# A change to a kernel

A Trainium2 kernel in Tile for eight cores. Each change is traced through the code before it is run; then its result is given, and at the end why.

## The inputs

From the reference program:

~~~python
kernel_name = 'mk_flamingo_gated_d1_seqx_r8_0db9f5'
~~~

The reference program's inputs, by name, type and shape, before any split over the cores:

~~~text
x: bfloat16 [32, 64, 512]
ctx_4096: bfloat16 [32, 64, 512]
g_xattn: bfloat16 [1]
g_ffn: bfloat16 [1]
L0_xattn_Wq: bfloat16 [512, 4096]
L0_xattn_Wk: bfloat16 [512, 512]
L0_xattn_Wv: bfloat16 [512, 512]
L0_xattn_Wo: bfloat16 [4096, 512]
L0_ffn_router_w: bfloat16 [512, 16]
L0_ffn_router_b: bfloat16 [16]
L0_ffn_router_bias: bfloat16 [16]
L0_ffn_ew1: bfloat16 [16, 512, 128]
L0_ffn_eb1: bfloat16 [16, 128]
L0_ffn_ew2: bfloat16 [16, 512, 128]
L0_ffn_eb2: bfloat16 [16, 128]
L0_ffn_ew3: bfloat16 [16, 128, 512]
L0_ffn_eb3: bfloat16 [16, 512]
L0_ffn_sw1: bfloat16 [512, 256]
L0_ffn_sb1: bfloat16 [256]
L0_ffn_sw2: bfloat16 [512, 256]
L0_ffn_sb2: bfloat16 [256]
L0_ffn_sw3: bfloat16 [256, 512]
L0_ffn_sb3: bfloat16 [512]
~~~

## The kernel

This version passes the check below.

~~~python
import math
from concourse import bass, mybir
from concourse.libnrt import (
    PhysicalAddress,
    get_dma_mask_from_physical,
    logical_to_physical_core_id,
)
from concourse.masks import make_identity
BF = mybir.dt.bfloat16
F32 = mybir.dt.float32
ALU = mybir.AluOpType
ACT = mybir.ActivationFunctionType
AX = mybir.AxisListType
D = 512
KT = 4
NB = 4
NG = 4
NH = 8
E = 16
EPS = 1e-5
SCALE = 1.0 / math.sqrt(128.0)
def input_shard_spec():
    ax = ("core_a", "core_b", "hbm")
    return {"x": (ax, None, None), "ctx_4096": (ax, None, None)}
def kernel(tc, ins, outs):
    nc = tc.nc
    ins = {n: v[tuple(slice(None) for _ in v.shape)] for n, v in ins.items()}
    x, ctx = ins["x"], ins["ctx_4096"]
    out = outs[0][:, :, :]
    xf = x.rearrange("(i b) s d -> i (b s) d", i=2)
    cf = ctx.rearrange("(i b) s d -> i (b s) d", i=2)
    outf = out.rearrange("(r i b) s d -> r i (b s) d", r=8, i=2)
    import contextlib
    with contextlib.ExitStack() as st:
        cp = st.enter_context(tc.sbuf_pool(name="const", bufs=1))
        wp = st.enter_context(tc.sbuf_pool(name="work", bufs=3))
        ps = st.enter_context(tc.psum_pool(name="ps", bufs=1))
        st.enter_context(tc.manual_schedule(engines={mybir.EngineType.SP}))
        nc.scalar.preload_act_table_set("exp_and_others")
        ident = cp.tile([128, 128], BF, name="ident")
        make_identity(nc, ident[:])
        mhalf = cp.tile([128, 2], F32, name="mhalf")
        nc.vector.memset(mhalf[:], -0.5)
        warm = cp.tile([128, D], BF, name="warm", tag="warm")
        nc.vector.memset(warm[:], 0.0)
        wps = ps.tile([128, D], F32, name="wps", tag="S", bufs=2)
        for _ in range(11):
            nc.tensor.matmul(wps[:], warm[:, 0:128], warm[:], start=True, stop=True)
        x_sb = cp.tile([128, 2, D], BF, name="x_sb")
        c_sb = cp.tile([128, 2, D], BF, name="c_sb")
        nc.sync.dma_start(out=x_sb[:, 0, :], in_=xf[0])
        nc.scalar.dma_start(out=x_sb[:, 1, :], in_=xf[1])
        nc.sync.dma_start(out=c_sb[:, 0, :], in_=cf[0])
        nc.scalar.dma_start(out=c_sb[:, 1, :], in_=cf[1])
        wk = cp.tile([128, KT, D], BF, name="wk", tag="wk")
        wv = cp.tile([128, KT, D], BF, name="wv")
        wq_d = ins["L0_xattn_Wq"].rearrange("(p k) n -> p k n", k=KT)
        wo_d = ins["L0_xattn_Wo"].rearrange("(g h p) n -> g p h n", g=NG, p=128)
        wqp = [cp.tile([128, 2, KT, NH * 128], BF, name=f"wq{j}", tag=f"wq{j}") for j in range(2)]
        wq = [wqp[g // 2][:, g % 2] for g in range(NG)]
        wo = [cp.tile([128, NH, D], BF, name=f"wo{g}", tag=f"wo{g}") for g in range(NG)]
        def load_q(g):
            nc.sync.dma_start(out=wq[g], in_=wq_d[:, :, g * 1024:(g + 1) * 1024])
        def load_o(g):
            nc.sync.dma_start(out=wo[g][:], in_=wo_d[g])
        nc.sync.dma_start(out=wk[:], in_=ins["L0_xattn_Wk"].rearrange("(p k) n -> p k n", k=KT))
        for z in range(2):
            nc.sync.dma_start(out=wq[0][:, :, z * 512:(z + 1) * 512], in_=wq_d[:, :, z * 512:(z + 1) * 512])
        nc.sync.dma_start(out=wv[:], in_=ins["L0_xattn_Wv"].rearrange("(p k) n -> p k n", k=KT))
        load_q(1)
        brow = cp.tile([128, 2, 128], BF, name="brow")
        nc.gpsimd.memset(brow[:], 0.0)
        nc.sync.dma_start(out=brow[0:16, 0, :], in_=ins["L0_ffn_eb1"])
        nc.sync.dma_start(out=brow[0:16, 1, :], in_=ins["L0_ffn_eb2"])
        srow = cp.tile([128, 2, 256], BF, name="srow")
        nc.gpsimd.memset(srow[:], 0.0)
        nc.sync.dma_start(out=srow[0:1, 0, :], in_=ins["L0_ffn_sb1"].unsqueeze(0))
        nc.sync.dma_start(out=srow[0:1, 1, :], in_=ins["L0_ffn_sb2"].unsqueeze(0))
        b3 = cp.tile([128, D], BF, name="b3")
        nc.gpsimd.memset(b3[:], 0.0)
        nc.sync.dma_start(out=b3[0:16, :], in_=ins["L0_ffn_eb3"])
        nc.sync.dma_start(out=b3[16:17, :], in_=ins["L0_ffn_sb3"].unsqueeze(0))
        rw = cp.tile([128, KT, E], BF, name="rw")
        nc.sync.dma_start(out=rw[:], in_=ins["L0_ffn_router_w"].rearrange("(p k) n -> p k n", k=KT))
        rbb = cp.tile([128, 2, E], BF, name="rbb")
        nc.gpsimd.memset(rbb[:], 0.0)
        nc.sync.dma_start(out=rbb[0:1, 0, :], in_=ins["L0_ffn_router_b"].unsqueeze(0))
        nc.sync.dma_start(out=rbb[:, 1, :], in_=ins["L0_ffn_router_bias"].partition_broadcast(128))
        gg = cp.tile([128, 2], BF, name="gg")
        nc.sync.dma_start(out=gg[:, 0:1], in_=ins["g_xattn"].partition_broadcast(128))
        nc.sync.dma_start(out=gg[:, 1:2], in_=ins["g_ffn"].partition_broadcast(128))
        for g in range(2, NG):
            load_q(g)
        for g in range(NG):
            load_o(g)
        sw1 = cp.tile([128, KT, 256], BF, name="sw1")
        sw2 = cp.tile([128, KT, 256], BF, name="sw2")
        sw3 = cp.tile([128, 2, D], BF, name="sw3")
        nc.sync.dma_start(out=sw1[:], in_=ins["L0_ffn_sw1"].rearrange("(p k) n -> p k n", k=KT))
        nc.sync.dma_start(out=sw2[:], in_=ins["L0_ffn_sw2"].rearrange("(p k) n -> p k n", k=KT))
        nc.sync.dma_start(out=sw3[:], in_=ins["L0_ffn_sw3"].rearrange("(a p) n -> p a n", p=128))
        ew = cp.tile([128, E, 3 * KT, 128], BF, name="ew")
        for q in range(4):
            es = slice(4 * q, 4 * q + 4)
            nc.sync.dma_start(out=ew[:, es, 0:KT, :], in_=ins["L0_ffn_ew1"][es].rearrange("e (p k) n -> p e k n", k=KT))
            nc.sync.dma_start(out=ew[:, es, KT:2 * KT, :], in_=ins["L0_ffn_ew2"][es].rearrange("e (p k) n -> p e k n", k=KT))
            nc.sync.dma_start(out=ew[:, es, 2 * KT:, :], in_=ins["L0_ffn_ew3"][es].rearrange("e p (k n) -> p e k n", k=KT))
        ewf = ew[:].rearrange("p e k n -> p (e k n)")
        NS, NX = 6, 4
        loop = [None]
        def sl_of(n):
            return bass.ds(loop[0], 1) if n == "i" else slice(n, n + 1)
        def ln_stats(srcs, tag):
            n = len(srcs)
            mv = wp.tile([128, n, 2], F32, name=f"mv{tag}")
            for i, s in enumerate(srcs):
                stt = wp.tile([128, 6], F32, name=f"bst{tag}{i}", tag="bst")
                nc.vector.bn_stats(out=stt[:], in_=s)
                nc.vector.bn_aggr(out=mv[:, i, :], in_=stt[:])
            return mv
        def ln_rstd(mv, n, tag):
            rs = wp.tile([128, n], F32, name=f"rs{tag}")
            nc.gpsimd.tensor_scalar_add(rs[:], mv[:, :, 1], EPS)
            nc.gpsimd.tensor_tensor(out=rs[:], in0=rs[:], in1=mhalf[:, 0:n], op=ALU.pow)
            return rs
        def ln_apply(src, dst, mv, rs, i):
            nc.vector.tensor_scalar(out=dst, in0=src, scalar1=mv[:, i, 0:1], scalar2=rs[:, i:i + 1], op0=ALU.subtract, op1=ALU.mult)
        hsT_all = cp.tile([128, KT, NB, 2, 64], BF, name="hsT_all")
        hsT = [hsT_all[:, :, :, z, :] for z in range(2)]
        def transpose_rows(src):
            pt = ps.tile([128, KT, 128], BF, name="pt", tag="T", bufs=2)
            sv = src.rearrange("p (c k) -> p k c", k=KT)
            for k in range(KT):
                nc.tensor.transpose(pt[:, k, :], sv[:, k, :], ident[:])
            return pt
        mvx = ln_stats([x_sb[:, i, :] for i in range(2)], "a")
        rsx = None
        for i in range(2):
            pt = transpose_rows(c_sb[:, i, :])
            (nc.scalar.copy if i == 0 else nc.vector.tensor_copy)(
                hsT[0][:, :, 2 * i:2 * i + 2], pt[:].rearrange("p k (b s) -> p k b s", b=2))
            if i == 0:
                rsx = ln_rstd(mvx, 2, "a")
        xns = []
        for i in range(2):
            xn = wp.tile([128, D], BF, name=f"xn{i}", tag="xn", bufs=2)
            ln_apply(x_sb[:, i, :], xn[:], mvx, rsx, i)
            xns.append(xn)
        for i in range(2):
            pt = transpose_rows(xns[i][:])
            (nc.vector.tensor_copy if i == 0 else nc.scalar.copy)(
                hsT[1][:, :, 2 * i:2 * i + 2], pt[:].rearrange("p k (b s) -> p k b s", b=2))
        kT = [cp.tile([128, NB, 128], BF, name=f"kT{g}") for g in range(NG)]
        vv = [cp.tile([128, D], BF, name=f"vv{b}") for b in range(NB)]
        qT = [[cp.tile([128, 2, NH, 64], BF, name=f"qT{g}_{t}", tag=f"qT{0 if (g, t) == (3, 0) else g}_{t}") for t in range(2)] for g in range(NG)]
        oT = [[cp.tile([128, NH, 128], BF, name=f"oT{g}_{t}") for t in range(2)] for g in range(NG)]
        def k_proj(g, part):
            pk = ps.tile([128, NB, 64], F32, name="pk", tag="Q", bufs=2)
            for k in range(KT):
                nc.tensor.matmul(pk[:], wk[:, k, g * 128:(g + 1) * 128], hsT[part][:, k], start=k == 0, stop=k == KT - 1)
            dst = kT[g][:, :, part * 64:part * 64 + 64]
            if g % 2 == 0:
                nc.vector.tensor_scalar_mul(dst, pk[:], SCALE)
            else:
                nc.scalar.activation(dst, pk[:], ACT.Copy, scale=SCALE)
        def v_proj(b):
            pk = ps.tile([128, D], F32, name="pk", tag="Q", bufs=2)
            for k in range(KT):
                nc.tensor.matmul(pk[:], hsT_all[:, k, b].rearrange("p z s -> p (z s)"), wv[:, k, :], start=k == 0, stop=k == KT - 1)
            nc.vector.tensor_copy(vv[b][:], pk[:])
        def q_proj(g, hp, on_dve=None, t=None):
            bs = slice(0, NB) if t is None else slice(2 * t, 2 * t + 2)
            nb = bs.stop - bs.start
            pq = ps.tile([128, 2, nb, 64], F32, name="pq", tag="Q", bufs=2)
            for hh in range(2):
                h = 2 * hp + hh
                for k in range(KT):
                    nc.tensor.matmul(pq[:, hh], wq[g][:, k, h * 128:(h + 1) * 128], hsT[1][:, k, bs], start=k == 0, stop=k == KT - 1)
            for z in ((0, 1) if t is None else (t,)):
                dst = qT[g][z][:, :, 2 * hp:2 * hp + 2, :].rearrange("p b h s -> p h b s")
                src = pq[:, :, 2 * z:2 * z + 2, :] if t is None else pq[:]
                (nc.vector.tensor_copy if (on_dve if on_dve is not None else z) else nc.scalar.copy)(dst, src)
        po = [ps.tile([128, D], F32, name=f"po{i}", tag="P", bufs=2) for i in range(2)]
        def o_proj(g, t, half):
            for h in range(4 * half, 4 * half + 4):
                nc.tensor.matmul(po[t][:], oT[g][t][:, h, :], wo[g][:, h, :], start=g == 0 and h == 0, stop=g == 3 and h == 7)
        def s_stage(g, b):
            s_ps = ps.tile([128, 4, 128], F32, name="s_ps", tag="S", bufs=2)
            for j in range(4):
                nc.tensor.matmul(s_ps[:, j, :], qT[g][b // 2][:, b % 2, 2 * j:2 * j + 2, :].rearrange("p h s -> p (h s)"), kT[g][:, b, :], start=True, stop=True)
            nm = wp.tile([128, 4], F32, name="nm", tag="nm")
            nc.vector.tensor_reduce(out=nm[:], in_=s_ps[:], axis=AX.X, op=ALU.max, negate=True)
            p_sb = wp.tile([128, 4, 128], BF, name="p_sb", tag="p_sb")
            sm = wp.tile([128, 4], F32, name="sm", tag="sm")
            for j in range(4):
                nc.scalar.activation(p_sb[:, j, :], s_ps[:, j, :], ACT.Exp, bias=nm[:, j:j + 1], scale=1.0, accum_out=sm[:, j:j + 1])
            return p_sb, sm
        def norm_stage(p_sb, sm):
            ri = wp.tile([128, 4], F32, name="ri", tag="ri")
            nc.vector.reciprocal(ri[:], sm[:])
            pn = wp.tile([128, 4, 128], BF, name="pn", tag="pn", bufs=3)
            nc.gpsimd.tensor_mul(pn[:], p_sb[:], ri[:].unsqueeze(2).to_broadcast([128, 4, 128]))
            return pn
        def t_stage(pn):
            t_ps = ps.tile([128, 4, 128], BF, name="t_ps", tag="T", bufs=2)
            for j in range(4):
                nc.tensor.transpose(t_ps[:, j, :], pn[:, j, :], ident[:])
            pT = wp.tile([128, 4, 128], BF, name="pT", tag="pT", bufs=2)
            nc.vector.tensor_copy(pT[:], t_ps[:])
            return pT
        def av_stage(g, b, pT, on_act=False):
            o_ps = ps.tile([128, NH, 64], F32, name="o_ps", tag="T", bufs=2)
            nc.tensor.matmul(o_ps[:].rearrange("p h s -> p (h s)"), vv[b][:, g * 128:(g + 1) * 128], pT[:].rearrange("p j c -> p (j c)"), start=True, stop=True)
            (nc.scalar.copy if on_act else nc.vector.tensor_copy)(oT[g][b // 2][:, :, b % 2 * 64:b % 2 * 64 + 64], o_ps[:])
        x1 = cp.tile([128, 2, D], F32, name="x1")
        xT = cp.tile([128, 2, KT, 128], BF, name="xT")
        gT = cp.tile([128, 2, 128], BF, name="gT")
        tg = cp.tile([128, 2], F32, name="tg")
        tie_i = cp.tile([128, E], mybir.dt.int32, name="tie_i")
        rbias = cp.tile([128, E], F32, name="rbias")
        g8 = cp.tile([128, 2, 8], F32, name="g8")
        gate = cp.tile([128, 2, E + 1], BF, name="gate")
        tie_f = cp.tile([128, E], F32, name="tie_f")
        keyc = cp.tile([128, E], F32, name="keyc")
        kp = cp.tile([128, 1], F32, name="kp")
        kp_i = cp.tile([128, 1], mybir.dt.int32, name="kp_i")
        ones = cp.tile([128, 128], BF, name="ones")
        mask = cp.tile([128, 2, E], BF, name="mask")
        key = cp.tile([128, 2, 2, E], F32, name="key")
        k16 = cp.tile([128, 2, E], F32, name="k16")
        offs = cp.tile([128, 2, 32], mybir.dt.int32, name="offs")
        hot = cp.tile([128, 2, E], BF, name="hot")
        def gates():
            nc.gpsimd.iota(tie_i[:], pattern=[[1, E]], base=0, channel_multiplier=0)
            nc.vector.tensor_copy(tie_f[:], tie_i[:])
            nc.vector.tensor_scalar_add(keyc[:], tie_f[:], 1.0)
            nc.gpsimd.iota(kp_i[:], pattern=[[1, 1]], base=1, channel_multiplier=1)
            nc.vector.memset(kp[:], -1.0)
            nc.vector.tensor_copy(kp[0:16, :], kp_i[0:16, :])
            nc.gpsimd.memset(gT[:], 0.0)
            nc.gpsimd.memset(ones[:], 1.0)
            nc.scalar.activation(tg[:], gg[:], ACT.Exp, scale=2.0)
            nc.vector.tensor_scalar_add(tg[:], tg[:], 1.0)
            nc.vector.reciprocal(tg[:], tg[:])
            nc.vector.tensor_scalar(out=tg[:], in0=tg[:], scalar1=-2.0, scalar2=1.0, op0=ALU.mult, op1=ALU.add)
            nc.vector.scalar_tensor_tensor(out=rbias[:], in0=tie_f[:], scalar=-5e-7, in1=rbb[:, 1, :], op0=ALU.mult, op1=ALU.add)
            nc.vector.memset(g8[:], -1e30)
            nc.vector.memset(gate[:], 1.0)
        def chain(t, hold=(0, 0)):
            nc.vector.scalar_tensor_tensor(out=x1[:, t, :], in0=po[t][:], scalar=tg[:, 0:1], in1=x_sb[:, t, :], op0=ALU.mult, op1=ALU.add)
            yield
            mv = ln_stats([x1[:, t, :]], f"b{t}")
            yield
            rs = ln_rstd(mv, 1, f"b{t}")
            yield
            xn = wp.tile([128, D], BF, name=f"xm{t}", tag="xn", bufs=2)
            ln_apply(x1[:, t, :], xn[:], mv, rs, 0)
            yield
            for _ in range(hold[0]):
                yield
            pt = transpose_rows(xn[:])
            nc.vector.tensor_copy(xT[:, t], pt[:])
            yield
            lg_ps = ps.tile([128, E], F32, name="lg_ps", tag="T", bufs=2)
            for k in range(KT):
                nc.tensor.matmul(lg_ps[:], xT[:, t, k, :], rw[:, k, :], start=k == 0, stop=False)
            nc.tensor.matmul(lg_ps[:], ones[:], rbb[:, 0, :], start=False, stop=True)
            yield
            nlm = wp.tile([128, 1], F32, name="nlm", tag="nlm")
            nc.vector.tensor_reduce(out=nlm[:], in_=lg_ps[:], axis=AX.X, op=ALU.max, negate=True)
            pe_ = wp.tile([128, E], F32, name="pe_", tag="pe_")
            pse = wp.tile([128, 1], F32, name="pse", tag="pse")
            nc.scalar.activation(pe_[:], lg_ps[:], ACT.Exp, bias=nlm[:], scale=1.0, accum_out=pse[:])
            yield
            pri = wp.tile([128, 1], F32, name="pri", tag="pri")
            nc.vector.reciprocal(pri[:], pse[:])
            yield
            sc = wp.tile([128, E], F32, name="sc", tag="sc")
            nc.vector.scalar_tensor_tensor(out=sc[:], in0=pe_[:], scalar=pri[:], in1=rbias[:], op0=ALU.mult, op1=ALU.add)
            yield
            nc.vector.tensor_reduce(out=g8[:, t, 0:4], in_=sc[:].rearrange("p (a b) -> p a b", b=4), axis=AX.X, op=ALU.max)
            yield
            gs8 = wp.tile([128, 8], F32, name="gs8", tag="gs8")
            nc.vector.max(out=gs8[:], in_=g8[:, t, :])
            yield
            msk = wp.tile([128, 4], F32, name="msk", tag="msk")
            nc.vector.tensor_scalar(out=msk[:], in0=g8[:, t, 0:4], scalar1=gs8[:, 1:2], scalar2=1.0, op0=ALU.is_ge, op1=ALU.subtract)
            yield
            mg = wp.tile([128, E], F32, name="mg", tag="mg")
            nc.vector.scalar_tensor_tensor(
                out=mg[:].rearrange("p (a b) -> p a b", b=4),
                in0=msk[:].unsqueeze(2).to_broadcast([128, 4, 4]), scalar=1e30,
                in1=sc[:].rearrange("p (a b) -> p a b", b=4), op0=ALU.mult, op1=ALU.add)
            yield
            ms8 = wp.tile([128, 8], F32, name="ms8", tag="ms8")
            nc.vector.max(out=ms8[:], in_=mg[:])
            yield
            nc.vector.tensor_scalar(out=mask[:, t, :], in0=mg[:], scalar1=ms8[:, 1:2], scalar2=None, op0=ALU.is_ge)
            yield
            for _ in range(hold[1]):
                yield
            cnt = ps.tile([128, E], F32, name="cnt", tag="T", bufs=2)
            nc.tensor.matmul(cnt[:], ones[:], mask[:, t, :], start=True, stop=True)
            yield
            nc.vector.scalar_tensor_tensor(out=key[:, t, 0, :], in0=cnt[:], scalar=0.5, in1=keyc[:], op0=ALU.is_ge, op1=ALU.mult)
            yield
            nc.vector.max(out=k16[:, t, 0:8], in_=key[:, t, 0, :])
            yield
            nc.vector.tensor_scalar(out=offs[:, t, 1:9], in0=k16[:, t, 0:8], scalar1=1.0, scalar2=1536.0, op0=ALU.max, op1=ALU.mult)
            if t == 1:
                nc.vector.tensor_tensor(out=offs[:, 1, 0:1], in0=k16[:, 0, NS:NS + 1], in1=k16[:, 1, NS:NS + 1], op=ALU.max)
            nc.vector.tensor_copy(offs[:, t, 21:22], k16[:, t, NS:NS + 1])
            yield
            nc.vector.scalar_tensor_tensor(out=gate[:, t, 0:E], in0=mg[:], scalar=ms8[:, 1:2], in1=sc[:], op0=ALU.is_ge, op1=ALU.mult)
            yield
            nc.vector.scalar_tensor_tensor(out=key[:, t, 1, :], in0=key[:, t, 0, :], scalar=k16[:, t, 7:8], in1=key[:, t, 0, :], op0=ALU.is_lt, op1=ALU.mult)
            yield
            gate_T(t)
            nc.vector.max(out=k16[:, t, 8:16], in_=key[:, t, 1, :])
            yield
            nc.vector.tensor_scalar(out=hot[:, t, :], in0=k16[:, t, :], scalar1=kp[:], scalar2=None, op0=ALU.is_equal)
            yield
            nc.vector.tensor_copy(offs[:, t, 20:21], k16[:, t, NS + NX:NS + NX + 1])
            nc.vector.tensor_scalar(out=offs[:, t, 9:1 + E], in0=k16[:, t, 8:16], scalar1=1.0, scalar2=1536.0, op0=ALU.max, op1=ALU.mult)
            yield
        def gate_T(t):
            gT_ps = ps.tile([17, 128], BF, name="gT_ps", tag="T", bufs=2)
            nc.tensor.transpose(gT_ps[:], gate[:, t, :], ident[:])
            nc.vector.tensor_copy(gT[0:17, t, :], gT_ps[:])
        nh = [0]
        def block(t, w1, w2, b1, b2, rows, gate_s, w3):
            nh[0] += 1
            hp = ps.tile([128, 2, 128], F32, name="hp", tag="QT"[nh[0] // 2 % 2], bufs=2)
            for j, (w, bb) in enumerate(((w1, b1), (w2, b2))):
                for k in range(KT):
                    nc.tensor.matmul(hp[:, j, :], w(k), xT[:, t, k, :], start=k == 0, stop=False)
                nc.tensor.matmul(hp[:, j, :], bb, rows, start=False, stop=True)
            th = wp.tile([128, 128], F32, name="th", tag="th", bufs=4)
            nc.scalar.activation(th[:], hp[:, 0, :], ACT.Tanh, scale=0.5)
            yield
            g2 = hp[:, 1, :]
            if gate_s is not None:
                g2 = wp.tile([128, 128], F32, name="g2", tag="g2", bufs=3)[:]
                nc.vector.tensor_mul(g2, hp[:, 1, :], gate_s)
                yield
            sl = wp.tile([128, 128], F32, name="sl", tag="sl", bufs=3)
            nc.vector.scalar_tensor_tensor(out=sl[:], in0=th[:], scalar=1.0, in1=hp[:, 0, :], op0=ALU.add, op1=ALU.mult)
            yield
            hh = wp.tile([128, 128], BF, name="hh", tag="hh", bufs=6)
            if gate_s is None:
                nc.vector.scalar_tensor_tensor(out=hh[:], in0=sl[:], scalar=0.5, in1=g2, op0=ALU.mult, op1=ALU.mult)
            else:
                nc.vector.tensor_mul(hh[:], sl[:], g2)
            yield (hh, w3)
        def shared_block(t, a):
            cs = slice(a * 128, a * 128 + 128)
            return block(t, lambda k: sw1[:, k, cs], lambda k: sw2[:, k, cs], srow[:, 0, cs], srow[:, 1, cs], ones[:], None, sw3[:, a, :])
        o1 = [{}, {}]
        def slot_block(t, n, gate_s):
            o = o1[t][n] - 1536
            return block(
                t,
                lambda k: ewf[:, bass.ds(o + k * 128, 128)],
                lambda k: ewf[:, bass.ds(o + (KT + k) * 128, 128)],
                brow[:, 0, :], brow[:, 1, :], hot[:, t, sl_of(n)].to_broadcast([128, 128]),
                gate_s, ewf[:, bass.ds(o + 2 * KT * 128, 512)])
        y = [None, None]
        def down(t, h, w3, first=False):
            nc.tensor.matmul(y[t][:], h, w3, start=first, stop=False)
        gsb = cp.tile([128, 2, NS, 128], BF, name="gsb", tag="wk")
        def gate_bc(t, ns, dst):
            gp = ps.tile([128, len(ns), 128], F32, name="gp", tag="S", bufs=2)
            for z, n in enumerate(ns):
                nc.tensor.matmul(gp[:, z, :], hot[:, t, sl_of(n)].to_broadcast([128, 128]), gT[:, t, :], start=True, stop=True)
            nc.scalar.activation(dst, gp[:], ACT.Copy, scale=0.5)
        def gates_bc(t):
            for i in range(0, NS, 3):
                gate_bc(t, list(range(i, i + 3)), gsb[:, t, i:i + 3, :])
        why = "offsets are built from expert indices 0..15"
        PE_ = [mybir.EngineType.PE]
        def slot_regs(t, n0, n):
            _, v = nc.values_load_multi_w_load_instructions(
                offs[0:1, t, 1 + n0:1 + n0 + n], engines=PE_, min_val=1536, max_val=16 * 1536, skip_runtime_bounds_check_because=why)
            o1[t].update(zip(range(n0, n0 + n), v))
        def one_slot(t, n, gate_s):
            *_, (h, w3) = slot_block(t, n, gate_s)
            nc.tensor.matmul(y[t][:], h[:], w3, start=False, stop=True)
        def overflow_tile(t):
            gx = wp.tile([128, NX, 128], BF, name="gx", tag="gx", bufs=1)
            ns = list(range(NS, NS + NX))
            slot_regs(t, NS, NX)
            gate_bc(t, ns, gx[:])
            for z, n in enumerate(ns):
                one_slot(t, n, gx[:, z, :])
            more = nc.values_load(offs[0:1, t, 20:21], min_val=0, max_val=16, skip_runtime_bounds_check_because=why)
            with tc.If(more > 0):
                with tc.For_i(NS + NX, E, 1) as i:
                    _, (o,) = nc.values_load_multi_w_load_instructions(
                        offs[0:1, t, bass.ds(i + 1, 1)], engines=PE_, min_val=1536, max_val=16 * 1536,
                        skip_runtime_bounds_check_because=why)
                    o1[t]["i"] = o
                    loop[0] = i
                    gs = wp.tile([128, 1, 128], BF, name="gs", tag="gs", bufs=1)
                    gate_bc(t, ["i"], gs[:])
                    one_slot(t, "i", gs[:, 0, :])
        def overflow():
            _, v = nc.values_load_multi_w_load_instructions(
                offs[0:1, 1, 0:1 + NS], min_val=0, max_val=16 * 1536, skip_runtime_bounds_check_because=why)
            o1[1] = dict(enumerate(nc.s_assert_within(r, min_val=1536, max_val=16 * 1536, skip_runtime_bounds_check_because=why) for r in v[1:]))
            with tc.If(v[0] > 0):
                for t in range(2):
                    live = nc.values_load(offs[0:1, t, 21:22], min_val=0, max_val=16, skip_runtime_bounds_check_because=why)
                    with tc.If(live > 0):
                        overflow_tile(t)
        res = [cp.tile([128, D], BF, name=f"res{t}", tag=("warm", "res1")[t]) for t in range(2)]
        rv = [cp.tile([128, 8, w], BF, name=f"rv{z}", tag=g) for z, (w, g) in enumerate(((D, "wq0"), (D // 2, "wq1"), (D // 2, "wo0")))]
        ccs = []
        def bias3(t, start=False):
            nc.tensor.matmul(y[t][:], gT[:, t, :], b3[:], start=start, stop=False)
        ready, n_down = [[], []], [0, 0]
        def down(t, final=False):
            h, w3 = ready[t].pop(0)
            nc.tensor.matmul(y[t][:], h[:], w3, start=n_down[t] == 0, stop=final)
            n_down[t] += 1
        def blk(t, b):
            g = b()
            next(g)
            if ready[t]:
                down(t)
            for r in g:
                if r is not None:
                    ready[t].append(r)
        def run(t, blocks, between, lag, last=False):
            cur = None
            def steps(g, n):
                for j, r in enumerate(g):
                    between(n, j)
                    if r is not None:
                        ready[t].append(r)
            for n, b in enumerate(blocks):
                g = b()
                next(g)
                while len(ready[t]) > lag:
                    down(t)
                if cur is not None:
                    steps(*cur)
                cur = (g, n)
            steps(*cur)
            while ready[t]:
                down(t, last and len(ready[t]) == 1)
        def open_y(t):
            y[t] = ps.tile([128, D], F32, name=f"y{t}", tag="P", bufs=2)
        def finish_res(t):
            for hs in halves[t]:
                nc.vector.scalar_tensor_tensor(out=res[t][:, hs], in0=y[t][:, hs], scalar=tg[:, 1:2], in1=x1[:, t, hs], op0=ALU.mult, op1=ALU.add)
            nc.sync.dma_start(out=outf[0, t], in_=res[t][:])
        halves = [[slice(0, D)], [slice(0, D // 2), slice(D // 2, D)]]
        def send(t):
            if t == 0:
                ccs.append(st.enter_context(tc.collective(
                    replica_groups=[list(range(8))], shared_outs=[r[:] for r in rv], sems=3)))
            cc = ccs[0]
            for arm in tc.SwitchCoreId([mybir.EngineType.Pool, mybir.EngineType.SP]):
                rank = arm.logical % 8
                if rank == 0 and t == 0:
                    cc.wait_entry_barrier(synchronizes=[r[:] for r in rv])
                if rank != 0:
                    src = arm.pa.phys
                    dst = logical_to_physical_core_id(arm.logical - rank, arm.node_id_4, trn_type="TRN2")
                    mask = get_dma_mask_from_physical(src, dst)
                    pa = PhysicalAddress.from_phys(dst)
                    es = [e for e in range(16) if mask >> e & 1][:8]
                    m = sum(1 << e for e in es)
                for z, hs in enumerate(halves[t]):
                    sem, dstt = cc.sems[t + z], rv[t + z]
                    if rank == 0:
                        cc.wait_inc(sem, 7 * 8, acquire=[dstt[:]])
                        nc.sync.dma_start(out=outf[1:8, t].rearrange("r p d -> p r d")[:, :, hs], in_=dstt[:, 1:8, :])
                    else:
                        cc.remote_dma(dstt[:, rank, :], res[t][:, hs], remote_sem=sem, pid=pa.pnc, routing_id=pa.rid, dma_engine_mask=m)
        def O(g, t):
            return [lambda h=h: o_proj(g, t, h) for h in range(2)]
        def Q(g, ps_, t=None):
            return [lambda p=p: q_proj(g, p, t=t) for p in ps_]
        def V(*bs):
            return [lambda b=b: v_proj(b) for b in bs]
        units = [(g, 2 * t + b) for t in range(2) for g in range(NG) for b in range(2)]
        npump = [(0, 0)] * 10 + [(0, 2), (1, 2), (2, 3), (3, 3), (3, 4), (2, 0)]
        SH0 = [lambda a=a: blk(0, lambda: shared_block(0, a)) for a in range(2)]
        SL0 = [lambda n=n: blk(0, lambda: slot_block(0, n, gsb[:, 0, n, :])) for n in range(NS)]
        fills = [
            (Q(1, (1, 2)), V(0)), (Q(1, (3,)), Q(2, (0,)) + V(1)),
            (Q(2, (1,)), Q(2, (2,))), (Q(2, (3,)), Q(3, (0, 1), 0)),
            (Q(3, (2, 3), 0), O(0, 0)[:1]), ([], O(0, 0)[1:]),
            ([], O(1, 0)), (V(2), []),
            ([], O(2, 0)), (V(3), []),
            ([], O(3, 0)), (Q(3, (0, 1), 1), []),
            (Q(3, (2, 3), 1), O(0, 1)[:1]), ([], O(0, 1)[1:] + SH0[:1]),
            ([], O(1, 1)[:1] + SH0[1:]), ([], O(1, 1)[1:]),
        ]
        for part in range(2):
            for g in range(NG):
                k_proj(g, part)
        for hp in range(4):
            q_proj(0, hp, hp % 2 == 1)
        q_proj(1, 0)
        pns = {}
        side = chain(0)
        for u, (g, b) in enumerate(units):
            pre, post = fills[u]
            def pump(n):
                for _ in range(n):
                    next(side, None)
            if u == 13:
                open_y(0)
            if u >= 2 and not pre:
                pT = t_stage(pns[u - 2])
            sp = s_stage(g, b)
            for f in pre:
                f()
            if u >= 2 and pre:
                pT = t_stage(pns[u - 2])
            pump(npump[u][0])
            for f in post:
                f()
            if u >= 2:
                av_stage(*units[u - 2], pT, on_act=u >= 8 and u % 2 == 0)
            pns[u] = norm_stage(*sp)
            pump(npump[u][1])
            if u == 8:
                gates()
        ET = mybir.EngineType
        with tc.manual_schedule(engines={ET.PE, ET.Activation, ET.DVE}):
            w2, w3 = O(2, 1), O(3, 1)
            pT = t_stage(pns[14])
            w2[0]()
            av_stage(*units[14], pT, on_act=True)
            pT = t_stage(pns[15])
            w2[1]()
            for _ in side:
                pass
            av_stage(*units[15], pT)
            for f in w3:
                f()
            slot_regs(0, 0, NS)
            gates_bc(0)
            bias3(0)
            c1 = chain(1)
            def pump(k):
                for _ in range(k):
                    next(c1, None)
            pump(3)
            plan = [[0, 0, 1], [0, 0, 1], [1, 1, 1], [2, 2, 2], [1, 2, 2], [2, 1, 2]]
            run(0, [lambda n=n: slot_block(0, n, gsb[:, 0, n, :]) for n in range(NS)],
                lambda n, j: pump(plan[n][j]), 1, last=True)
            open_y(1)
            run(1, [lambda a=a: shared_block(1, a) for a in range(2)], lambda n, j: pump(1), 1)
            for _ in c1:
                pass
        overflow()
        with tc.manual_schedule(engines={ET.PE, ET.Activation, ET.DVE}):
            gates_bc(1)
            finish_res(0)
            bias3(1)
        send(0)
        with tc.manual_schedule(engines={ET.PE, ET.Activation, ET.DVE}):
            run(1, [lambda n=n: slot_block(1, n, gsb[:, 1, n, :]) for n in range(NS)],
                lambda n, j: None, 1, last=True)
            finish_res(1)
        send(1)
~~~

## The check

Each version is built for the chip and then run in the instruction-level simulator with its race detector on. The run must end, and the outputs must be finite and agree with the reference within bounds. A version can fail by a data race, a semaphore race, a deadlock, NaN or inf, wrong values, a read of memory that it has not written, or a refusal by the build. The simulator fills memory that was never written with NaN and refuses most reads of bytes that still belong to an earlier tile. Tile gives a tile its slot at its first write; tiles of one tag take their slots in the order in which the code first writes them, while other ready work may be reordered; a deadlock over slots is found when the kernel is built.

## Change 1, to the kernel above

~~~diff
--- before.py
+++ after.py
@@ -208,8 +208,8 @@
             pT = wp.tile([128, 4, 128], BF, name="pT", tag="pT", bufs=2)
             nc.vector.tensor_copy(pT[:], t_ps[:])
             return pT
-        def av_stage(g, b, pT, on_act=False):
-            o_ps = ps.tile([128, NH, 64], F32, name="o_ps", tag="T", bufs=2)
+        def av_stage(g, b, pT, on_act=False, tag="T"):
+            o_ps = ps.tile([128, NH, 64], F32, name="o_ps", tag=tag, bufs=2)
             nc.tensor.matmul(o_ps[:].rearrange("p h s -> p (h s)"), vv[b][:, g * 128:(g + 1) * 128], pT[:].rearrange("p j c -> p (j c)"), start=True, stop=True)
             (nc.scalar.copy if on_act else nc.vector.tensor_copy)(oT[g][b // 2][:, :, b % 2 * 64:b % 2 * 64 + 64], o_ps[:])
         x1 = cp.tile([128, 2, D], F32, name="x1")
@@ -299,7 +299,7 @@
             yield
             for _ in range(hold[1]):
                 yield
-            cnt = ps.tile([128, E], F32, name="cnt", tag="T", bufs=2)
+            cnt = ps.tile([128, E], F32, name="cnt", tag="QT"[t], bufs=2)
             nc.tensor.matmul(cnt[:], ones[:], mask[:, t, :], start=True, stop=True)
             yield
             nc.vector.scalar_tensor_tensor(out=key[:, t, 0, :], in0=cnt[:], scalar=0.5, in1=keyc[:], op0=ALU.is_ge, op1=ALU.mult)
@@ -324,13 +324,13 @@
             nc.vector.tensor_scalar(out=offs[:, t, 9:1 + E], in0=k16[:, t, 8:16], scalar1=1.0, scalar2=1536.0, op0=ALU.max, op1=ALU.mult)
             yield
         def gate_T(t):
-            gT_ps = ps.tile([17, 128], BF, name="gT_ps", tag="T", bufs=2)
+            gT_ps = ps.tile([17, 128], BF, name="gT_ps", tag="QT"[t], bufs=2)
             nc.tensor.transpose(gT_ps[:], gate[:, t, :], ident[:])
             nc.vector.tensor_copy(gT[0:17, t, :], gT_ps[:])
         nh = [0]
         def block(t, w1, w2, b1, b2, rows, gate_s, w3):
             nh[0] += 1
-            hp = ps.tile([128, 2, 128], F32, name="hp", tag="QT"[nh[0] // 2 % 2], bufs=2)
+            hp = ps.tile([128, 2, 128], F32, name="hp", tag="Q" if nh[0] <= 2 else "QT"[nh[0] // 2 % 2], bufs=2)
             for j, (w, bb) in enumerate(((w1, b1), (w2, b2))):
                 for k in range(KT):
                     nc.tensor.matmul(hp[:, j, :], w(k), xT[:, t, k, :], start=k == 0, stop=False)
@@ -346,7 +346,7 @@
             sl = wp.tile([128, 128], F32, name="sl", tag="sl", bufs=3)
             nc.vector.scalar_tensor_tensor(out=sl[:], in0=th[:], scalar=1.0, in1=hp[:, 0, :], op0=ALU.add, op1=ALU.mult)
             yield
-            hh = wp.tile([128, 128], BF, name="hh", tag="hh", bufs=6)
+            hh = wp.tile([128, 128], BF, name="hh", tag="hs" if gate_s is None else "hh", bufs=2 if gate_s is None else 5)
             if gate_s is None:
                 nc.vector.scalar_tensor_tensor(out=hh[:], in0=sl[:], scalar=0.5, in1=g2, op0=ALU.mult, op1=ALU.mult)
             else:
@@ -430,7 +430,7 @@
             for r in g:
                 if r is not None:
                     ready[t].append(r)
-        def run(t, blocks, between, lag, last=False):
+        def run(t, blocks, between, lag, last=False, drain=True, tail=()):
             cur = None
             def steps(g, n):
                 for j, r in enumerate(g):
@@ -445,8 +445,10 @@
                 if cur is not None:
                     steps(*cur)
                 cur = (g, n)
+            for f in tail:
+                f()
             steps(*cur)
-            while ready[t]:
+            while ready[t] and drain:
                 down(t, last and len(ready[t]) == 1)
         def open_y(t):
             y[t] = ps.tile([128, D], F32, name=f"y{t}", tag="P", bufs=2)
@@ -524,7 +526,7 @@
             for f in post:
                 f()
             if u >= 2:
-                av_stage(*units[u - 2], pT, on_act=u >= 8 and u % 2 == 0)
+                av_stage(*units[u - 2], pT, on_act=u >= 8 and (u % 2 == 0 or u >= 14), tag="TQ"[u >= 14])
             pns[u] = norm_stage(*sp)
             pump(npump[u][1])
             if u == 8:
@@ -534,12 +536,12 @@
             w2, w3 = O(2, 1), O(3, 1)
             pT = t_stage(pns[14])
             w2[0]()
-            av_stage(*units[14], pT, on_act=True)
+            av_stage(*units[14], pT, on_act=True, tag="Q")
             pT = t_stage(pns[15])
             w2[1]()
             for _ in side:
                 pass
-            av_stage(*units[15], pT)
+            av_stage(*units[15], pT, tag="Q")
             for f in w3:
                 f()
             slot_regs(0, 0, NS)
@@ -550,11 +552,22 @@
                 for _ in range(k):
                     next(c1, None)
             pump(3)
-            plan = [[0, 0, 1], [0, 0, 1], [1, 1, 1], [2, 2, 2], [1, 2, 2], [2, 1, 2]]
+            open_y(1)
+            plan = [[0, 0, 1], [0, 0, 1], [1, 1, 1], [2, 2, 2], [1, 2, 2], [1, 0, 0]]
+            gens = []
+            def start_shared():
+                bias3(1, start=True)
+                n_down[1] = 1
+                for a in range(2):
+                    gens.append(shared_block(1, a))
+                    next(gens[-1])
             run(0, [lambda n=n: slot_block(0, n, gsb[:, 0, n, :]) for n in range(NS)],
-                lambda n, j: pump(plan[n][j]), 1, last=True)
-            open_y(1)
-            run(1, [lambda a=a: shared_block(1, a) for a in range(2)], lambda n, j: pump(1), 1)
+                lambda n, j: pump(plan[n][j]), 1, last=True, tail=[start_shared])
+            for g in gens:
+                for r in g:
+                    if r is not None:
+                        ready[1].append(r)
+                pump(3)
             for _ in c1:
                 pass
         overflow()
~~~

### Trace

1. The hunks in order.
 - `av_stage` gains a `tag` for its PSUM tile `o_ps`.
 - `cnt` and `gT_ps` take `"QT"[t]`, so Q for row tile 0 and T for row tile 1.
 - `hp` is Q for `nh[0] <= 2`.
 - `hh` splits into tag `hs` (2 buffers) for shared blocks and `hh` (5) for slot blocks.
 - `run` gains `drain` and `tail`.
 - The loop's `av_stage` uses Q and ScalarE from u = 14; the two tail calls use Q.
 - `open_y(1)` moves ahead of `run(0, ...)`. `start_shared` opens `y[1]` with a bias matmul, sets `n_down[1] = 1`, and starts both shared blocks of tile 1. `plan[5]` shrinks, and the two generators finish later with `pump(3)` each.

2. Step numbers of `chain`: x1 1, stats 2, rstd 3, apply 4, transpose and xT 5, logits 6, exp 7, pri 8, sc 9, g8 10, gs8 11, msk 12, mg 13, ms8 14, mask 15, cnt 16, key 17, k16 18, offs 19, gate 20, second key 21, gate_T 22, hot 23, last offs 24.

3. Tile 0, `npump`. Cumulative: 2 after u = 10, 5 after 11, 10 after 12, 16 after 13, 23 after 14, then 24 and the end at 15. So `cnt` is written at the end of u = 13 and read by the first pump of u = 14. `gT_ps` is written and copied inside step 22, late in u = 14.

4. Can the Q tag tie itself up there? Q order from u = 13: hp(SH0[0]), cnt, hp(SH0[1]), o_ps at u = 14, gT_ps, o_ps at u = 15, o_ps for unit 14, o_ps for unit 15. With two slots each tile needs at most the one two places earlier released.
 - SH0[1] at u = 14 needs SH0[0], which `blk` ran to its end.
 - o_ps at u = 14 needs cnt, read in step 17 before it in the code.
 - Every later one is copied out within its own function.
 All readers precede the next claimant in the code and depend only on earlier code, so no cycle forms. In the manual block, `av_stage(*units[14], ...)` and `[15]` wait only for copies already issued.

5. Sizes: `o_ps` is 512 fp32, one 2 KiB bank; `gT_ps` and `cnt` are smaller. The tags S, T, Q and P still hold two banks each, eight in all. ScalarE may read PSUM, so the `nc.scalar.copy` at u = 15 is legal.

6. SBUF: `hh` plus `hs` is 7 × 256 bytes against 6 × 256. With 32-byte padding, the const tags sum to 189440 bytes: weights and routing buffers up to `ew` 137216; hsT, kT and vv 12288; qT with its seven tags 14336; oT 16384; x1, xT and gT 6656; small ones 1536; res1 1024. The work tags before the change: 16 small at 96 = 1536, three at 192 = 576, xn, p_sb, pn and pT 10240, th, g2, sl and hh 6656, gx and gs 1280; total 20288. That is 209728, now 209984. The Trainium skill's SBUF page gives about 208 KiB usable, so about 2,800 remain.

7. Is the bias added twice? `start_shared` runs `bias3(1, start=True)`, and `bias3(1)` still stands after `overflow()`. The answer depends on `gT[:, 1, :]` at the first call. Pumped by then: `pump(3)`, then `steps` for n = 0 to 4. A slot block yields four times; `next(g)` takes the first, so `steps` calls `between` with j = 0, 1, 2. The sums are 1, 1, 3, 6, 5 = 16, making 19. `tail` precedes `steps(5)`. Step 22 has not been issued, so `gT[:, 1, :]` still holds `nc.gpsimd.memset(gT[:], 0.0)` over all 128 partitions. `b3` was zeroed and loaded, hence finite. The product is zero, and the start flag overwrites the whole [128, 512] tile with zeros and sets the bits. The real bias is added once, later.

8. Could `gate_T(1)` overtake that read? It is issued after it in the code and writes the same `gT` bytes; Tile orders the write after the earlier read. In the manual block its transpose also follows the bias matmul on the TensorE queue, and the DVE copy waits on that transpose.

9. Slot of `y[1]`: P order is po0, po1, y0, y1. `po[1]` is last read at chain(1) step 1, inside `pump(3)`; `y[1]`'s first write is in the tail. `y[0]` is in the other bank, so the clear by the start flag cannot touch it.

10. T and Q in `run(0)`. Shared blocks used nh = 1, 2. Slot n = 0 is nh 3 on T, n = 1 and 2 (nh 4, 5) Q, n = 3 and 4 (nh 6, 7) T, n = 5 (nh 8) Q.
 - First trips: pt (step 5) comes in `steps(1)`, after nh 3 was read in `steps(0)`.
 - Middle: logits come in `steps(2)` beside open nh 6; nh 7 needs logits or nh 6 released. The nh 6 readers in `steps(3)` bring chain steps 9 to 14, all DVE, so they need nothing TensorE issues after nh 7.
 - `steps(4)`: cnt is written at j = 1, after nh 7's `sl` read, and step 17 reads it.
 - Tail: nh 9 on Q takes nh 5's slot while nh 8 is open; nh 10 on T finds nh 7 and cnt both read.
 - Last: gT_ps for tile 1 comes after generator 0, with only nh 10 holding T; cnt's slot is free.

11. Do the shared blocks read ready `xT[:, 1]`? Step 5 ran in `steps(1)`, well before the tail. Open `th` tiles at the tail: slot 5 and two shared, three of four buffers. `sl` is made and used per generator.

12. Do later chain steps all run? `plan[5]` gives step 20. Generator 0 then pumps 21, 22, 23; generator 1 pumps 24 and the end. All precede `overflow()`, which reads `offs`; step 19 wrote the first slots.

13. `hs`: four tiles in two buffers. Both SH0 products are consumed by `down(0)` before `run(0)` ends; the new two are written after that. They stay in `ready[1]` across `overflow()`, where slot blocks use only `hh`, so nothing claims `hs`.

14. Final `run(1, ...)`: at n = 0 `ready[1]` holds two, so one `down`; n = 1 none; then one each trip, and the rest at the end with the stop on the last. Since `n_down[1]` is 1, `start` is False throughout, so neither the zeros nor any overflow sum from `one_slot` is cleared. `drain` keeps its default and `run(0)` empties `ready[0]`. Eight products plus one bias reach `y[1]`.

15. Weighing. No ordering, slot or value fault appears. The riskiest new access is the early bias matmul on `gT[:, 1, :]`; the gT memset together with the count of 19 pumps closes it. The remaining doubt is the builder's slot handling over the rearranged Q and T sequence. The forecast is a pass.

Verdict before the run: it passes the check (chance of passing: 87 in 100).

### Result

The version passed the check.

## Why change 1 passed

A near version deadlocked:

~~~text
concourse.bass_interp.DeadlockException: Deadlock detected!
Tile hh_1469 (needed by I-1427, BassTileConditionalBlock from kernel.py::410) is waiting for a slot of tag 'hh' (without tag= or offset=, a tile's tag is its name) of pool 'work' (bufs=6); only 2 of that tag's slots are held (by hh_1393, hh_1403), but this control-flow block can't start until as many are free as its body uses.
If the tiles on a line above must be live at the same time, raise bufs= for their tag or give some of them another tag.
Core 0, ins I-1733, InstMatmult from kernel.py::374 deadlocked waiting for instruction I-1708, InstMatmult from kernel.py::374 to start in instruction I-1733
[cut]
~~~

From that version to this one:

~~~diff
--- before.py
+++ after.py
@@ -347,5 +347,5 @@
             nc.vector.scalar_tensor_tensor(out=sl[:], in0=th[:], scalar=1.0, in1=hp[:, 0, :], op0=ALU.add, op1=ALU.mult)
             yield
-            hh = wp.tile([128, 128], BF, name="hh", tag="hh", bufs=6)
+            hh = wp.tile([128, 128], BF, name="hh", tag="hs" if gate_s is None else "hh", bufs=2 if gate_s is None else 5)
             if gate_s is None:
                 nc.vector.scalar_tensor_tensor(out=hh[:], in0=sl[:], scalar=0.5, in1=g2, op0=ALU.mult, op1=ALU.mult)
@@ -553,7 +553,10 @@
                     next(c1, None)
             pump(3)
+            open_y(1)
             plan = [[0, 0, 1], [0, 0, 1], [1, 1, 1], [2, 2, 2], [1, 2, 2], [1, 0, 0]]
             gens = []
             def start_shared():
+                bias3(1, start=True)
+                n_down[1] = 1
                 for a in range(2):
                     gens.append(shared_block(1, a))
@@ -561,5 +564,4 @@
             run(0, [lambda n=n: slot_block(0, n, gsb[:, 0, n, :]) for n in range(NS)],
                 lambda n, j: pump(plan[n][j]), 1, last=True, tail=[start_shared])
-            open_y(1)
             for g in gens:
                 for r in g:
~~~

The easiest place to break was the pair of shared products of row tile 1. The change finishes them before `overflow()`, but they stay in `ready[1]` until `run(1, ...)` after it. `tag="hs" if gate_s is None else "hh"` puts them in a tag that nothing inside the conditional block uses.

In the near version they sat in `hh` with `bufs=6`. Its message states the deciding rule: a control-flow block "can't start until as many are free as its body uses", while `hh_1393` and `hh_1403` are held. By the code those two are the shared products, since `run(0, ...)` has emptied `ready[0]` by then: only matmuls after the block release them, and the block waits for them. In the passing version `run(0, ...)` empties `ready[0]`, so all five `hh` buffers are free. The kernel before the change was protected by its `run(1, ...)` over the shared blocks, which drained both before `overflow()`.

From the code, `bias3(1, start=True)` with `n_down[1] = 1` matters too. Without it `one_slot` would add to an unopened `y[1]`, and the first later `down(1)`, with its start flag, would discard those sums. The near version stopped at its deadlock, so that is not run. `gT[:, 1, :]` is still zero at this first bias, so the real bias counts once.

On a chip. No chip run of this version is shown, and a pass in the simulator leaves that open.

The trace in hindsight. The forecast was right. Step 13 decided it: the shared products stay live across `overflow()`, where the slot blocks use only `hh`. Step 14 adds that `run(0)` leaves `ready[0]` empty. Neither states the message's rule that the block needs its slots free before it starts, but together they satisfy it. Step 14 also closes the early clear of `y[1]`. Step 15 ranks the early bias matmul as riskiest, while the near version broke on `hh`.

The recount agrees: 19 pumps before the tail, the Q and T sequences, and 209984 bytes against about 208 KiB. The pass settles step 15's doubt about the slot order of Q and T.

To carry over. When a change leaves tiles live across a Tile control-flow block whose body does not use them, check that their tag still has as many free slots as the body uses. Also check that a PSUM sum which the block adds to is opened before the block and not restarted after it.
